# A change to a kernel

A Trainium2 kernel in raw Bass. Each change is traced through the code before it is run; then its result is given, and at the end why.

## The inputs

From the reference program:

~~~python
kernel_name = 'mk_pixart_resid_d2_seqx_r4_76b3ec'
~~~

The reference program's inputs, by name, type and shape:

~~~text
x: float32 [1, 2048, 256]
ctx_1024: float32 [1, 1601, 256]
condB_tau: float32 [1]
fside_BxS2_0: float32 [1, 1601]
condB_pt: float32 [1]
_lenS2: int32 [1]
L0_xcond_Wq: float32 [256, 256]
L0_xcond_bq: float32 [256]
L0_xcond_Wk: float32 [256, 256]
L0_xcond_bk: float32 [256]
L0_xcond_Wv: float32 [256, 256]
L0_xcond_bv: float32 [256]
L0_xcond_Wo: float32 [256, 256]
L0_xcond_bo: float32 [256]
L0_ffn_router_w: float32 [8, 256]
L0_ffn_router_b: float32 [8]
L0_ffn_expert_w: float32 [8, 256, 256]
L0_ffn_expert_b: float32 [8, 256]
L1_xcond_W_a: float32 [256, 256]
L1_xcond_W_c: float32 [256, 512]
L1_ffn_slot_init: float32 [64, 256]
L1_ffn_w1: float32 [512, 128]
L1_ffn_b1: float32 [128]
L1_ffn_w2: float32 [128, 64]
L1_ffn_b2: float32 [64]
L1_ffn_tau: float32 [1]
L1_ffn_Wih: float32 [768, 256]
L1_ffn_Whh: float32 [768, 256]
L1_ffn_bih: float32 [768]
L1_ffn_bhh: float32 [768]
L1_ffn_wq: float32 [256, 64]
L1_ffn_bq: float32 [64]
L1_ffn_wk: float32 [256, 64]
L1_ffn_bk: float32 [64]
L1_ffn_wv: float32 [256, 256]
L1_ffn_bv: float32 [256]
L1_ffn_ln_g: float32 [256]
L1_ffn_ln_b: float32 [256]
L1_ffn_wvp: float32 [256, 256]
L1_ffn_bvp: float32 [256]
L1_ffn_wo: float32 [256, 256]
L1_ffn_bo: float32 [256]
~~~

## The kernel

This version passes the check below. Parts that the changes do not touch are left out, as marked.

~~~python
from contextlib import ExitStack
import concourse.bass as bass
from concourse import mybir
F32 = mybir.dt.float32
BF16 = mybir.dt.bfloat16
I32 = mybir.dt.int32
ALU = mybir.AluOpType
ACT = mybir.ActivationFunctionType
AX = mybir.AxisListType
P = 128
T, D = 2048, 256
S = 1601
H, E = 16, 16
KT = D // P
CT = 512
NC = T // CT
TT = CT // P
HG = 4
NG = H // HG
ST = (S + P - 1) // P
LAST = S - (ST - 1) * P
NX = 8
NE = 2 * TT * NX // 4
W = 256
NS, TOPK = 64, 8
DQ, DH = 64, 128
QUARTERS = 4
SPLIT = (S + QUARTERS - 1) // QUARTERS
QUARTER_START = [min(q * SPLIT, S - SPLIT) for q in range(QUARTERS)]
UNITS = TT * HG * QUARTERS
# ... lines 31 to 34 left out
PART_GROUPS = ((0, 0, 3), (3, 1, 2), (5, 2, 1))
PART_OF_ROW = (0, 1, 2, 0, 1, 0)
K_PARTS = len(PART_OF_ROW)
DELTA_ROW = 96
# ... lines 39 to 69 stand in the diff
    if not (isinstance(value, int) and value <= 0):
        eng.wait_ge(sem, value)
def units_of(k):
# ... lines 73 to 92 left out
    for name, after, lag, hold in JOBS:
# ... lines 94 to 126 left out
def rows_of(st):
    return LAST if st == ST - 1 else P
def build(nc, io):
    with ExitStack() as ctx:
        def sb(name, shape, dt=F32):
            return ctx.enter_context(nc.sbuf_tensor(name, shape, dt))
        def ps(name, shape, dt=F32):
            return ctx.enter_context(nc.psum_tensor(name, shape, dt))
# ... lines 135 to 140 stand in the diff
        kst_raw = sb("k_stack", [P, H * S // 2 + 8])
        kst = kst_raw[:, 0:H * S // 2].bitcast(BF16).rearrange("p (h s) -> p h s", h=H)
        qst = sb("q_stack", [P, NG, HG, CT], BF16)
        v_sb = sb("v_heads", [P, ST, H, 32])
        probs_raw = sb("probs", [P, 2 * HG * CT])
        probs = probs_raw[:].rearrange("p (b h t) -> p b h t", b=2, h=HG)
        ctxT = probs_raw[:, 0:KT * S].rearrange("p (k s) -> p k s", k=KT)
        expert_w = sb("expert_w", [P, KT, NX * D])
        wqkv = expert_w[:].rearrange("p k n -> p (k n)")[:, 0:3 * KT * D]\
# ... lines 150 to 154 left out
        scratch = sb("scratch", [P, CT])
        wo_rows = sb("wo_rows", [P, KT, D])
        alphaT_raw = sb("alphaT", [P, T])
        alphaT = alphaT_raw[0:NS + 1, :]
        xa = sb("xa", [P, TT, D])
        attc_flat = attc_raw[:]
        k_part = [[raw[:, at:at + (S + 1) // 2].bitcast(BF16) for raw, at in places]
                  for places in ([(kst_raw, 3 * HG * S // 2 + a * (S + 1) // 2) for a in range(3)],
                                 [(alphaT_raw, 0), (alphaT_raw, (S + 1) // 2), (attc_raw, 0)])]
        q_part = [raw[:, at:at + 3 * CT // 2].bitcast(BF16).rearrange("p (a t) -> p a t", a=3)
                  for raw, at in ((probs_raw, KT * S), (kst_raw, 3 * HG * S // 2 + 3 * (S + 1) // 2))]
        xb = sb("xb", [P, TT, D])
        xn = sb("xn", [P, TT, D + 1])
        xnT = sb("xnT", [P, KT, CT])
# ... lines 169 to 171 left out
        q32 = work[:].rearrange("p t w -> p (t w)").rearrange("p (m n) -> p m n", m=2)
        rest = work2[:].rearrange("p t w -> p (t w)").rearrange("p (m n) -> p m n", m=2)
        ident = sb("ident", [P, P])
# ... lines 175 to 186 left out
        w1 = sb("w1", [P, 2 * KT, DH])
        w2 = sb("w2", [DH, NS])
        rw = sb("router_w", [P, KT, NX])
        rb = sb("router_b", [P, NX])
# ... lines 191 to 211 stand in the diff
        mxc = sb("mxc", [P, HG * TT])
        mrow = sb("mrow", [HG * TT, 2, P], BF16)
# ... lines 214 to 260 left out
        x_end = probs_raw[:].rearrange("p (a d) -> p a d", d=D)
        ps_e = [ps(f"ps_e{i}", [P, CT]) for i in range(2)]
# ... lines 263 to 271 stand in the diff
            max_ready max_taken mx_ready
            qk_ready exp_done pv_done o_taken
# ... lines 274 to 280 left out
        ctx_loaded = [sem(f"ctx_loaded{i}") for i in range(ST // 3)]
        w_loaded = [sem(f"w_loaded{i}") for i in range(3)]
        q_stored = [sem(f"q_stored{i}") for i in range(2)]
        k_loaded = [sem(f"k_loaded{g}") for g in range(NG)]
        q_loaded = [sem(f"q_loaded{g}") for g in range(NG)]
        m_loaded = [sem(f"m_loaded{g}") for g in range(NG)]
        x_start = [sem(f"x_start{i}") for i in range(2)]
# ... lines 288 to 295 left out
        def wait_filled(eng, job, c):
            eng.wait_ge(bank_filled[JOB[job, c] % 2], JOB[job, c] // 2 + 1)
        def taken(ins, job, c):
            ins.then_inc(bank_taken[JOB[job, c] % 2], 1)
        def wait_taken(eng, job, c):
            eng.wait_ge(bank_taken[JOB[job, c] % 2], JOB[job, c] // 2 + 1)
        block = ctx.enter_context(nc.Block())
        const_loads = [
# ... lines 304 to 308 left out
            (rb[:], io["router_b"].partition_broadcast(P)),
            (bo0[:], io["L0_bo"].partition_broadcast(P)),
            (b2[:], io["b2"].partition_broadcast(P)),
# ... lines 312 to 319 stand in the diff
            (wqs, io["wq"].rearrange("(k p) n -> p k n", p=P)), (wks, io["wk"].rearrange("(k p) n -> p k n", p=P)),
            (wvs, io["wv"].rearrange("(k p) n -> p k n", p=P)), (wvps, io["wvp"].rearrange("(k p) n -> p k n", p=P)),
            (wos, io["wo"].rearrange("(k p) n -> p k n", p=P)),
            (wvpT, io["wvpT"].rearrange("(k p) n -> p k n", p=P)), (slot_cols, io["slot_cols"]),
            (b_ih, io["bih"].partition_broadcast(NS)), (b_hh, io["bhh"].partition_broadcast(NS)),
            (b_v, io["bv"].partition_broadcast(NS)), (slot0, io["slot_init"]), (svo[NS:NS + 1, :], io["L1_bo"].unsqueeze(0)), (b_qk[:, 0:1], io["bq"].rearrange("(p a) -> p a", a=1)),
# ... lines 326 to 332 stand in the diff
            kind, i, m = BLOCKS[b]
            if kind == "K":
                return k_part[m][a][:, k_cols[i][0]:k_cols[i][0] + k_cols[i][1]]
            return q_part[m][:, a, :]
        def v_psum(i):
# ... lines 338 to 343 stand in the diff
                    src = q_parts[part, HG * E * g:HG * E * (g + 1), chunk * CT:chunk * CT + CT]
                    eng.dma_start(qst[16 * (j + i):16 * (j + i) + 16, g, :, :], src.rearrange("(e h) t -> e h t", h=HG))\
                       .then_inc(q_loaded[g], 16)
        @block.sync
        def _(sp):
            def load_w(i, name):
                sp.dma_start(wqkv[:, i], io[name].rearrange("(k p) n -> p k n", p=P)).then_inc(w_loaded[i], 16)
            def load_ctx(i):
                at_col, n = k_cols[i]
# ... lines 353 to 427 stand in the diff
            for k in range(KT):
                sp.dma_start(expert_w[:, k, :], io["expert_wT"][k]).then_inc(s["ld_expert"], 16)
            def store_x3(c):
                sp.wait_ge(s["x3_ready"], c + 1)
                sp.dma_start(x3_dram[:, c * TT:c * TT + TT, :], xres[:]).then_inc(s["x3_stored"], 16)
# ... lines 433 to 439 stand in the diff
                            store_x3(c - 1)
                            sp.wait_ge(s["x3_stored"], 16 * c)
                        sp.dma_start(xres[:], x_dram[:, c * TT:c * TT + TT, :]).then_inc(s["x_loaded"], 16)
# ... lines 443 to 446 left out
            for dst, src in slot_loads:
                sp.dma_start(dst, src).then_inc(s["ld_slot"], 16)
# ... lines 449 to 455 left out
            for g in range(NG):
                sp.wait_ge(q_loaded[g], 96 * (NC + (g < 3)))
            sp.wait_ge(m_loaded[0], 32 * (NC + 1))
            sp.wait_ge(s["out_stored"], 16 * NC)
        @block.gpsimd
        def _(pool):
# ... lines 462 to 464 left out
            pool.memset(ones_sb, 1.0).then_inc(s["consts_set"], 1)
            pool.memset(xn[:, :, D:D + 1], 1.0)
            pool.memset(slot_acc[:], 0.0)
            pool.memset(v_sb[:, :, :, E:32], 1.0).then_inc(s["v_ones_set"], 1)
# ... lines 469 to 473 left out
            def shift():
# ... lines 475 to 478 left out
                pool.tensor_tensor(off[:], mean_2[:], mean_2[:], ALU.add).then_inc(s["off_ready"], 1)
            def scale_shift(i):
                pool.drain()
                if i:
                    pool.wait_ge(s["xn_ready"], i)
                rsqrt(i + 1)
                pool.drain()
                shift()
            def rest_of(b):
                n = block_cols(b)
                pool.wait_ge(s["blk_parts"], b - 1)
                pool.wait_ge(s["blk_hi"], b + 1)
                pool.tensor_tensor(rest[:, b % 2, 0:n], q32[:, b % 2, 0:n], part(b, 0), ALU.subtract).then_inc(s["blk_rest"], 1)
            def low_of(b):
                n = block_cols(b)
# ... lines 494 to 510 stand in the diff
                    rest_of(BLOCK[step])
                if step[0] == "P":
# ... lines 513 to 519 stand in the diff
                    .then_inc(s["xres_ready"], 1)
                for i in range(1, 4):
# ... lines 522 to 525 left out
            pool.tensor_scalar(small[:, 9:10], small[:, 8:9], 1e-5, None, ALU.add)
            pool.drain()
# ... lines 528 to 555 stand in the diff
                if kind == "P":
                    block_mid(BLOCK[args])
                if kind == "C":
# ... lines 559 to 567 stand in the diff
                    need(act, s["xnT_psum"], i)
                    for t in range(TT):
                        last = act.activation(xn[:, t, 0:D], (xa, xb)[i % 2][:, t, :], ACT.Identity, bias=off[:, t:t + 1],
                                              scale=rstd[:, t:t + 1])
                    last.then_inc(s["xn_ready"], 1)
                if kind == "T":
                    act.wait_ge(s["xnT_psum"], args[0] + 1)
                    act.copy(xnT[:], ps_m[:, RING:RING + 2, :]).then_inc(s["xnT_ready"], 1)
                if kind == "M":
                    act.wait_ge(s["masks_ready"], 2)
                    act.activation(gauss[:], iota_w[:], ACT.Exp, scale=-1.0 / 128.0).then_inc(s["gauss_ready"], 1)
                if kind == "X":
                    act.wait_ge(s["win_psum"], 2)
                    act.copy(win_v[:], ps_o[:].rearrange("p (k w) -> p k w", k=KT)).then_inc(s["win_copied"], 1)
# ... lines 582 to 586 left out
            def exp(c, k, h):
                n = rows_of(k % ST)
                act.wait_ge(s["qk_ready"], SLOTS * HG * c + HG * k + h + 1)
                act.activation(probs[0:n, k % 2, h, :], ps_e[h % 2][0:n, :], ACT.Exp).then_inc(s["exp_done"], 1)
            def take_o(c, g):
                act.wait_ge(s["pv_done"], SLOTS * c + ST * (g + 1))
                if NG * c + g:
                    wait_filled(act, "o", NG * c + g - 1)
                act.copy(o_raw[:], ps_o[:]).then_inc(s["o_taken"], 1)
# ... lines 596 to 655 left out
            def chunk(c):
                work = begin(behind(c - 1)) if c else None
                for k in range(SLOTS):
                    g, st = k // ST, k % ST
# ... lines 660 to 678 left out
        def _(pe):
            def project(b):
# ... lines 681 to 692 stand in the diff
                    if k == 0:
                        yield
                mm.then_inc(s["blk_psum"], 1)
            def window_keys():
                pe.wait_ge(s["ld_encwin"], 16)
# ... lines 698 to 705 left out
            def window_values():
                pe.wait_ge(s["v_taken"], ST)
# ... lines 708 to 715 left out
            def max_unit(u, c, j):
                g, n1 = j % NG, NG * c + j
                t, h, q = u // (QUARTERS * HG), (u // QUARTERS) % HG, u % QUARTERS
# ... lines 719 to 725 stand in the diff
                          start=True, stop=True).then_inc(s["max_ready"], 1)
            def max_rows(n1):
                pe.wait_ge(s["mx_ready"], n1 + 1)
                bank_free(pe, "m", n1)
                filled(pe.transpose(bank("m", n1)[0:HG * TT, 0:P], mxc[:], ident[:]), "m", n1)
            def step(kind, *args):
# ... lines 732 to 736 left out
                if kind == "T":
                    i = args[0]
                    pe.wait_ge(s["xn_ready"], i + 1)
                    if i == 2:
                        pe.wait_ge(s["hb_ready"], 1)
# ... lines 742 to 747 left out
                if kind == "V":
                    i = args[0]
                    n = rows_of(i)
                    pe.wait_ge(w_loaded[1], 16)
                    pe.wait_ge(ctx_loaded[N_COLS - 1], 16)
# ... lines 753 to 756 left out
                    mm.then_inc(s["v_psum"], 1)
                if kind == "M":
                    pe.wait_ge(s["ld_const"], N_CONST)
# ... lines 760 to 780 stand in the diff
                    if at == v:
                        step(*now)
# ... lines 783 to 786 left out
            pe.wait_ge(s["blk_hi"], N_BLOCKS)
            def pv(c, k):
                g, st = k // ST % NG, k % ST
# ... lines 790 to 810 left out
            def slot_state():
                pe.wait_ge(s["ld_slot"], 16 * len(slot_loads))
                product(ps_e[0][0:NS, :], slotT, whhT[:, :, 0:2 * D], last=False)
                product(ps_e[1][0:NS, 0:D], slotT, whhT[:, :, 2 * D:3 * D]).then_inc(s["p_gh"], 1)
# ... lines 815 to 970 left out
            def chunk(c):
                work = begin(behind(c - 1)) if c else None
                for k in range(SLOTS):
                    g, st = k // ST, k % ST
# ... lines 975 to 977 left out
                    for h in range(HG):
                        need(pe, s["exp_done"], HG * SLOTS * c + HG * k + h - 1)
                        pe.matmul(ps_e[h % 2][0:n, :], kst[0:ROWS, HG * g + h, P * st:P * st + n],
                                  qst[0:ROWS, g, h, :], start=True, stop=True).then_inc(s["qk_ready"], 1)
# ... lines 982 to 1015 left out
            pe.matmul(ps_x[0:NS, 0:NS], qkT[:, 0, :], qkT[:, 1, :], start=True, stop=True).then_inc(s["p_lg"], 1)
            keep_warm(1, ps_m[:, 0, :])
            pe.wait_ge(s["p_attn"], 1)
            pe.transpose(ps_x[0:NS, P:P + NS], att_s, ident[0:NS, 0:NS]).then_inc(s["p_attT_ps"], 1)
# ... lines 1020 to 1025 left out
            product(ps_m[0:NS, 2, 0:D], sT, wvo, first=False).then_inc(s["p_svo"], 1)
            keep_warm(1, ps_m[:, 0, :])
            pe.wait_ge(s["p_svo_sb"], 1)
            for c in range(NC):
                if c >= 2:
                    pe.wait_ge(s["out_ready"], c - 1)
                for t in range(TT):
                    mm = pe.matmul(ps_m[:, 2 * (c % 2) + t // 2, D * (t % 2):D * (t % 2) + D],
                                   alphaT[:, CT * c + P * t:CT * c + P * t + P], svo, start=True, stop=True)
                mm.then_inc(s["out_psum"], 1)
# ... lines 1036 to 1048 stand in the diff
                dve.tensor_scalar(tau[:, 2:3], cond_tau, scale, None, ALU.mult)
                dve.tensor_scalar(win_f[:, 2:3], cond_pt, -float(W // 2), 0.0, ALU.add, ALU.max)
                dve.tensor_copy(win_f[:, 4:5], win_i[:, 0:1])
# ... lines 1052 to 1059 left out
                dve.tensor_copy(win_i[:, 1:2], win_f[:, 3:4]).then_inc(s["masks_ready"], 1)
                dve.tensor_scalar(rtau[:, 0:1], rtau[:, 0:1], 0.1, None, ALU.add)
                dve.drain()
# ... lines 1063 to 1077 stand in the diff
                dve.tensor_scalar(gauss[:], iota_w[:], win_f[:, 6:7], None, ALU.is_le)
                dve.tensor_scalar(iota_w[:], iota_w[:], cond_pt, None, ALU.subtract)
# ... lines 1080 to 1083 left out
                dve.tensor_tensor(iota_w[:], iota_w[:], iota_w[:], ALU.mult).then_inc(s["masks_ready"], 1)
# ... lines 1085 to 1098 left out
            def take_max(u, n1):
                t, h, q = u // (QUARTERS * HG), (u // QUARTERS) % HG, u % QUARTERS
                dve.wait_ge(s["max_ready"], UNITS * n1 + u + 1)
# ... lines 1102 to 1108 left out
            def max_out(n1):
                wait_filled(dve, "m", n1)
# ... lines 1111 to 1114 left out
            def step(kind, *args):
                if kind in "KQ" and BLOCK[(kind, *args)] < EARLY:
                    split(BLOCK[(kind, *args)])
                if kind == "L":
                    i = args[0]
# ... lines 1120 to 1137 stand in the diff
                                      keep[:].unsqueeze(1).broadcast_to((P, KT, W)), ALU.mult).then_inc(s["win_masked"], 1)
                    dve.wait_ge(s["gauss_ready"], 1)
                    dve.tensor_tensor(enc_win[:], enc_win[:], gauss[:].unsqueeze(1).broadcast_to((P, KT, W)), ALU.mult)\
# ... lines 1141 to 1151 left out
                    max_out(0)
            def normalise(n):
# ... lines 1154 to 1160 stand in the diff
                at = HG * E * (n % NG)
                taken(dve.tensor_tensor(att[:, :, at:at + HG * E].rearrange("p t (j e) -> p t j e", j=HG), turned[:, :, :, 0:E],
# ... lines 1163 to 1177 left out
            def behind(c):
# ... lines 1179 to 1198 left out
                dve.tensor_tensor(lg8[:], lg8[:], top, ALU.subtract).then_inc(s["lg8_ready"], 1)
# ... lines 1200 to 1309 left out
            def chunk(c):
                work = begin(behind(c - 1)) if c else None
                for k in range(SLOTS):
                    g, st = k // ST, k % ST
# ... lines 1314 to 1337 left out
            dve.tensor_scalar(vec, slot_acc[:, 0:D], small[:, 1:2], None, ALU.mult).then_inc(s["p_si"], 1)
            def copy_T(ready, done):
                dve.wait_ge(s[ready], 1)
                dve.tensor_copy(sT, ps_x[:, 0:KT * NS].rearrange("p (k n) -> p k n", k=KT)).then_inc(s[done], 1)
            copy_T("p_siT_ps", "p_siT")
            dve.wait_ge(s["p_gi"], 1)
            dve.tensor_tensor(rz, ps_e[0][0:NS, :], b_ih[:, 0:2 * D], ALU.add).then_inc(s["p_rz"], 1)
# ... lines 1345 to 1349 left out
            dve.tensor_tensor(gate_n, gate_n, hid_n, ALU.add).then_inc(s["p_npre"], 1)
# ... lines 1351 to 1355 left out
            dve.tensor_tensor(s_new, s_new, gate_n, ALU.add).then_inc(s["p_snew"], 1)
# ... lines 1357 to 1360 left out
            dve.tensor_tensor(comm, ps_m[0:NS, 3, 0:D], b_v, ALU.add).then_inc(s["p_qkT"], 1)
# ... lines 1362 to 1364 left out
            dve.tensor_scalar(small[:, 2:3], small[:, 4:5], -(DQ ** -0.5), None, ALU.mult).then_inc(s["p_nmax"], 1)
# ... lines 1366 to 1368 left out
            dve.tensor_scalar(att_s, att_s, small[:, 5:6], None, ALU.mult).then_inc(s["p_attn"], 1)
            dve.wait_ge(s["p_attT_ps"], 1)
            dve.tensor_copy(att_sT, ps_x[0:NS, P:P + NS]).then_inc(s["p_attT"], 1)
# ... lines 1372 to 1378 left out
            dve.tensor_scalar(y_ln, y_ln, small[:, 7:8], small[:, 10:11], ALU.subtract, ALU.mult).then_inc(s["p_y"], 1)
# ... lines 1380 to 1383 left out
            for c in range(NC):
                dve.wait_ge(s["out_psum"], c + 1)
                tok = x_end[:, TT * c:TT * c + TT, :].rearrange("p (b a) d -> p b (a d)", b=2)
                dve.tensor_tensor(tok, tok, ps_m[:, 2 * (c % 2):2 * (c % 2) + 2, :], ALU.add).then_inc(s["out_ready"], 1)
def kernel(**inputs):
# ... lines 1389 to 1391 left out
    from concourse.bass_utils import run_bass_kernel_spmd
    x = {k: np.asarray(v) for k, v in inputs.items()}
# ... lines 1394 to 1406 stand in the diff
        "slot_init": x["L1_ffn_slot_init"], "slot_initT": x["L1_ffn_slot_init"].T,
        "w1": x["L1_ffn_w1"], "b1": x["L1_ffn_b1"], "w2": x["L1_ffn_w2"], "b2": x["L1_ffn_b2"],
# ... lines 1409 to 1419 left out
    io = {k: nc.dram_tensor(f"in_{k}", a.shape, _mybir.dt.from_np(a.dtype), kind="ExternalInput").ap() for k, a in arrays.items()}
    io["out"] = nc.dram_tensor("out_0", (T, D), _mybir.dt.float32, kind="ExternalOutput").ap()
# ... lines 1422 to 1424 left out
~~~

## The check

Each version is built for the chip and then run in the instruction-level simulator with its race detector on. The run must end, and the outputs must be finite and agree with the reference within bounds. A version can fail by a data race, a semaphore race, a deadlock, NaN or inf, wrong values, a read of memory that it has not written, or a refusal by the build. The simulator fills memory that was never written with NaN and refuses most reads of bytes that still belong to an earlier tile.

## Change 1, to the kernel above

~~~diff
--- before.py
+++ after.py
@@ -39,31 +39,38 @@
 MAX_ROW = 99
 ROWS = 101
 N_COLS = (S + CT - 1) // CT
-BLOCKS = ([("K", i, 0) for i in range(N_COLS)] + [("Q", 0, 0), ("Q", 0, 1)] + [("K", i, 1) for i in range(N_COLS)]
+BLOCKS = ([("K", i, 0) for i in range(N_COLS)] + [("Q", 0, 0)] + [("K", i, 1) for i in range(N_COLS)] + [("Q", 0, 1)]
           + [("Q", i, m) for i in range(1, NC) for m in range(2)])
 BLOCK = {block: b for b, block in enumerate(BLOCKS)}
-EARLY = N_COLS + 2
-V_EARLY = 8
-START = [("D",), ("C",), ("L", 0), ("K", 0, 0), ("K", 1, 0), ("N", 0), ("K", 2, 0), ("T", 0), ("K", 3, 0), ("Q", 0, 0), ("Q", 0, 1)]
+EARLY = N_COLS + 1
+V_EARLY = 5
+HALVES = ((0, 2 * CT, 1), (2 * CT, S, N_COLS - 1))
+GATHER_SP, GATHER_ACT = (0, 4, 2), (1, 5, 3)
+START = [("D",), ("L", 0), ("C",), ("K", 0, 0), ("N", 0), ("S",), ("K", 1, 0), ("T", 0), ("K", 2, 0), ("K", 3, 0), ("G", 0),
+         ("Q", 0, 0), ("G", 1), ("g",)]
 START += [("V", i) for i in range(V_EARLY)]
 BESIDE = []
-PIECES = ([[("K", 0, 1)], [("F",)], [("V", 8)], [("P", "K", 0, 1), ("K", 1, 1)], [("F",)], [("V", 9)], [("P", "K", 1, 1), ("K", 2, 1)],
-           [("F",)], [("V", 10)], [("P", "K", 2, 1), ("K", 3, 1), ("F",)], [("T", 1), ("P", "K", 3, 1)], [("V", 11)]]
-          + [[("Q", 1, 0)], [("F",)], [("P", "Q", 1, 0), ("Q", 1, 1)], [("F",), ("M",)], [("V", 12)], [("T", 2), ("P", "Q", 1, 1)]]
-          + [[("Q", 2, 0)], [("F",)], [("W",)], [("F",)], [("P", "Q", 2, 0), ("Q", 2, 1)], [("F",)], [("T", 3), ("P", "Q", 2, 1)]]
+PIECES = ([[("K", 0, 1)], [("F",)], [("V", 5)], [("P", "K", 0, 1), ("K", 1, 1)], [("F",)], [("V", 6)], [("P", "K", 1, 1), ("K", 2, 1)],
+           [("F",)], [("V", 7)], [("P", "K", 2, 1), ("K", 3, 1), ("F",)], [("V", 8)], [("T", 1), ("P", "K", 3, 1)]]
+          + [[("Q", 0, 1)], [("F",)], [("V", 9)], [("P", "Q", 0, 1), ("Q", 1, 0)], [("F",)], [("V", 10)], [("P", "Q", 1, 0), ("Q", 1, 1)],
+             [("F",), ("M",)], [("T", 2), ("P", "Q", 1, 1)]]
+          + [[("Q", 2, 0)], [("F",)], [("V", 11)], [("P", "Q", 2, 0), ("Q", 2, 1)], [("F",)], [("W",)], [("F",)], [("V", 12)],
+             [("T", 3), ("P", "Q", 2, 1)]]
           + [[("Q", 3, 0)], [("F",)], [("X",)], [("F",)], [("P", "Q", 3, 0), ("Q", 3, 1)], [("F",)]])
+SPACE = 2
+WARM = 10
 for i, piece in enumerate(PIECES):
-    BESIDE += [(1 + 12 * i // 5, step) for step in piece]
+    BESIDE += [(SPACE * i, step) for step in piece]
     for step in piece:
         if step[0] == "T":
-            BESIDE += [(12 * i // 5 - 11, ("L", step[1])), (12 * i // 5 - 4, ("N", step[1]))]
+            BESIDE += [(max(SPACE * i - 15, 0), ("L", step[1])), (SPACE * i - 7, ("N", step[1]))]
         if step[0] == "V":
-            BESIDE += [(3 + 12 * i // 5, ("v", step[1]))]
+            BESIDE += [(SPACE * i + 1, ("v", step[1]))]
         if step[0] == "M":
-            BESIDE += [(12 * i // 5 - 6, ("U",)), (3 + 12 * i // 5, ("u",))]
+            BESIDE += [(SPACE * i - 8, ("U",)), (SPACE * i + 2, ("u",))]
         if step[0] == "W":
-            BESIDE += [(6 + 12 * i // 5, ("w",))]
-BESIDE += [(76, ("P", "Q", 3, 1))]
+            BESIDE += [(SPACE * i + 5, ("w",))]
+BESIDE += [(SPACE * len(PIECES) + 2, ("P", "Q", 3, 1)), (UNITS + 8, ("m",))]
 BESIDE.sort(key=lambda step: step[0])
 NEVER = 1 << 20
 def need(eng, sem, value):
@@ -135,6 +142,7 @@
         def sem(name):
             return ctx.enter_context(nc.semaphore(name))
         q_parts = nc.dram_tensor("q_parts", (3, D, T + CT), BF16, kind="Internal").ap()
+        d_parts = nc.dram_tensor("d_parts", (3, ST * P), BF16, kind="Internal").ap()
         x3_dram = nc.dram_tensor("x3", (T, D), F32, kind="Internal").ap().rearrange("(a p) d -> p a d", p=P)
         x_dram = io["x"].rearrange("(a p) d -> p a d", p=P)
         xres = sb("xres", [P, TT, D])
@@ -191,21 +199,20 @@
         rank = sb("rank", [P, NX])
         eb = sb("expert_b_tiles", [TT * NX, TT, D])
         bo0 = sb("bo0", [P, D])
-        bv0 = scratch[:, 0:D]
+        bv_rows = scratch[:, 0:KT * P].rearrange("p (k t) -> p k t", k=KT)
         b2 = sb("b2", [P, NS])
         b1 = sb("b1", [P, 1])
         hbias = sb("hbias", [P, 1])
         slotT = sb("slotT", [P, KT, NS])
         slot_mean = sb("slot_mean", [P, KT])
-        cond = sb("cond", [P, 2 * KT + 3])
+        cond = sb("cond", [P, 3 * KT + 3])
         qk_bias = cond[:, 0:2 * KT].rearrange("p (i k) -> p i k", i=2)
         cond_tau, cond_pt, slot_tau = (cond[:, 2 * KT + i:2 * KT + i + 1] for i in range(3))
+        bv_cols = cond[:, 2 * KT + 3:3 * KT + 3]
         tau = sb("tau", [P, 4])
         rtau = sb("rtau", [P, 2])
-        q_flat = qst[:].rearrange("p g h t -> p (g h t)")
-        delta3 = q_flat[0:H, 0:3 * S].rearrange("p (a s) -> p a s", a=3)
-        delta_a = q_flat[0:H, 3 * S + 1:5 * S + 1].bitcast(F32)
-        delta_b = expert_w[:].rearrange("p k n -> p (k n)")[0:H, 3 * KT * D:3 * KT * D + S]
+        delta_a, delta_b = sb("delta", [ST, P]), sb("delta_rest", [ST, P])
+        delta3 = sb("delta_parts", [ST, 3, P], BF16)
         aT = work2[:].rearrange("p (k a) w -> p k (a w)", k=KT)
         ones_sb = xres[:].rearrange("p t d -> p (t d)")[0:H, :].bitcast(BF16)
         mx = sb("mx", [P, QUARTERS, HG * TT])
@@ -263,9 +270,9 @@
         ps_m = ps("ps_m", [P, RING + 2, CT])
         ps_o = ps("ps_o", [P, CT])
         ps_x = ps_m[:, RING + 1, :]
-        names = """ld_const ld_early ld_cond ld_encwin ld_expert ld_delta ld_delta_k ld_ones ld_fill ld_k ld_slot
+        names = """ld_const ld_early ld_cond ld_encwin ld_expert ld_delta delta_stored ld_delta_k ld_ones ld_fill ld_k ld_slot
             x_loaded x3_stored x_end_loaded
-            fills_set consts_set v_ones_set q0_copied delta_hi delta_parts window_start masks_ready
+            fills_set consts_set v_ones_set wq_scaled q0_copied delta_hi delta_parts window_start masks_ready
             blk_psum blk_hi blk_rest blk_mid blk_parts v_psum v_taken
             var_ready rstd_ready off_ready xn_ready xnT_psum xnT_ready
             win_psum win_copied win_masked win_scaled gauss_ready hb_psum hb_ready mean_ready
@@ -312,8 +319,8 @@
             (b1[:], io["b1"].rearrange("(p a) -> p a", a=1)),
             (slotT[:], io["slot_initT"].rearrange("(k p) n -> p k n", p=P)),
             (wa, io["L1_W_aT"].rearrange("(k p) n -> p k n", p=P)),
+            (wo_rows[:], io["L0_WoT"].rearrange("(k p) n -> p k n", p=P)),
         ]
-        wo_loads = [(wo_rows[:], io["L0_WoT"].rearrange("(k p) n -> p k n", p=P))]
         eb_loads = [(eb[NX * t:NX * t + NX, t, :], io["expert_b"]) for t in range(TT)]
         slot_loads = [
             (wihT, io["WihT"].rearrange("(k p) n -> p k n", p=P)), (whhT, io["WhhT"].rearrange("(k p) n -> p k n", p=P)),
@@ -326,7 +333,7 @@
             (b_qk[:, 1:2], io["bk"].rearrange("(p a) -> p a", a=1)),
         ]
         N_CONST = 16 * len(const_loads)
-        N_FILL = 16 * (len(wo_loads) + len(eb_loads))
+        N_FILL = 16 * len(eb_loads)
         k_cols = [(i * CT, min(CT, S - i * CT)) for i in range((S + CT - 1) // CT)]
         N_BLOCKS = len(BLOCKS)
         def part(b, a):
@@ -338,6 +345,22 @@
             return ps_m[0:rows_of(i), i % RING, 0:D] if i < V_EARLY else ps_o[0:rows_of(i), 0:D]
         def block_cols(b):
             return k_cols[BLOCKS[b][1]][1] if BLOCKS[b][0] == "K" else CT
+        def k_loads(g):
+            return K_PARTS * (2 if g == 0 else 1) + (g == 3)
+        def move_k(eng, g, rows, first_col=0, end_col=S):
+            m, first = g * HG // (P // E), g * HG % (P // E)
+            for j in rows:
+                eng.dma_start(kst[16 * j:16 * j + 16, HG * g:HG * g + HG, first_col:end_col],
+                              k_part[m][PART_OF_ROW[j]][E * first:E * (first + HG), first_col:end_col]).then_inc(k_loaded[g], 16)
+        def move_q(eng, g, rows):
+            m, first = g * HG // (P // E), g * HG % (P // E)
+            for j in rows:
+                part = [a for start, a, copies in PART_GROUPS for _ in range(copies)][j]
+                eng.dma_start(qst[16 * j:16 * j + 16, g, :, :], q_part[m][E * first:E * (first + HG), part, :])\
+                   .then_inc(q_loaded[g], 16)
+        def load_m(eng, g):
+            for a in range(2):
+                eng.dma_start(qst[MAX_ROW + a:MAX_ROW + a + 1, g, :, :], mrow[:, a, :]).then_inc(m_loaded[g], 16)
         def load_q(eng, g, chunk):
             for j, part, n in PART_GROUPS:
                 for i in range(n):
@@ -353,75 +376,64 @@
                 sp.dma_start(ctxT[:, :, at_col:at_col + n],
                              io["ctxT"].rearrange("(k p) s -> p k s", p=P)[:, :, at_col:at_col + n])\
                   .then_inc(ctx_loaded[i], 16)
+            sp.dma_start(xa[:], x_dram[:, 0:TT, :]).then_inc(x_start[0], 16)
             load_w(0, "L0_WkT")
             load_ctx(0)
-            sp.dma_start(xa[:], x_dram[:, 0:TT, :]).then_inc(x_start[0], 16)
-            for i in range(1, N_COLS):
+            load_ctx(1)
+            load_w(2, "L0_WqT")
+            for i in range(2, N_COLS):
                 load_ctx(i)
-            load_w(2, "L0_WqT")
             load_w(1, "L0_WvT")
+            sp.dma_start(xb[:], x_dram[:, TT:2 * TT, :]).then_inc(x_start[1], 16)
             sp.wait_ge(s["consts_set"], 1)
-            for r in (MAX_ROW, MAX_ROW + 1):
-                sp.dma_start(kst[r:r + 1, 0:3 * HG, :], ones_sb[0:3 * HG, 0:S]).then_inc(s["ld_k"], 16)
-            for g in range(NG):
-                sp.dma_start(qst[DELTA_ROW:DELTA_ROW + 3, g, :, :], ones_sb[0:3, :]).then_inc(s["ld_ones"], 16)
+            sp.dma_start(kst[MAX_ROW:MAX_ROW + 2, 0:3 * HG, :], ones_sb[0:2, 0:S].unsqueeze(1).broadcast_to((2, 3 * HG, S)))\
+              .then_inc(s["ld_k"], 16)
+            sp.dma_start(qst[DELTA_ROW:DELTA_ROW + 3, :, :, :].rearrange("p g h t -> p g (h t)"),
+                         ones_sb[0:3, :].unsqueeze(1).broadcast_to((3, NG, HG * CT))).then_inc(s["ld_ones"], 16)
             sp.wait_ge(s["delta_parts"], 1)
-            for a in range(3):
-                sp.dma_start(kst[DELTA_ROW + a:DELTA_ROW + a + 1, 0:3 * HG, :], delta3[0:3 * HG, a, :])\
-                  .then_inc(s["ld_delta_k"], 16)
-            def gather_k(g):
-                m, first = g * HG // (P // E), g * HG % (P // E)
-                sp.wait_ge(s["blk_parts"], BLOCK["K", N_COLS - 1, m] + 1)
-                for j, a in enumerate(PART_OF_ROW):
-                    sp.dma_start(kst[16 * j:16 * j + 16, HG * g:HG * g + HG, :], k_part[m][a][E * first:E * (first + HG), 0:S])\
-                      .then_inc(k_loaded[g], 16)
-            def first_q(g):
-                m, first = g * HG // (P // E), g * HG % (P // E)
-                sp.wait_ge(s["blk_parts"], BLOCK["Q", 0, m] + 1)
-                for j, a, copies in PART_GROUPS:
-                    for i in range(copies):
-                        sp.dma_start(qst[16 * (j + i):16 * (j + i) + 16, g, :, :], q_part[m][E * first:E * (first + HG), a, :])\
-                          .then_inc(q_loaded[g], 16)
+            sp.dma_start(d_parts.rearrange("a (p s) -> p a s", s=P), delta3[:]).then_inc(s["delta_stored"], 16)
+            sp.wait_ge(s["delta_stored"], 16)
+            sp.dma_start(kst[DELTA_ROW:DELTA_ROW + 3, 0:3 * HG, :], d_parts[:, 0:S].unsqueeze(1).broadcast_to((3, 3 * HG, S)))\
+              .then_inc(s["ld_delta_k"], 16)
             def store_q(i, m):
                 sp.wait_ge(s["blk_parts"], BLOCK["Q", i, m] + 1)
                 sp.dma_start(q_parts[:, P * m:P * m + P, CT * i:CT * i + CT].rearrange("a p n -> p a n"), q_part[m])\
                   .then_inc(q_stored[m], 16)
-            def load_m(g):
-                for a in range(2):
-                    sp.dma_start(qst[MAX_ROW + a:MAX_ROW + a + 1, g, :, :], mrow[:, a, :]).then_inc(m_loaded[g], 16)
-            gather_k(0)
-            sp.wait_ge(s["ld_delta_k"], 48)
-            first_q(0)
-            sp.dma_start(xb[:], x_dram[:, TT:2 * TT, :]).then_inc(x_start[1], 16)
+            rows = range(K_PARTS)
+            for first_col, end_col, last_block in HALVES:
+                sp.wait_ge(s["blk_parts"], BLOCK["K", last_block, 0] + 1)
+                move_k(sp, 0, GATHER_SP, first_col, end_col)
+            sp.wait_ge(s["blk_parts"], BLOCK["Q", 0, 0] + 1)
+            move_q(sp, 0, GATHER_SP)
+            move_q(sp, 1, rows)
+            store_q(0, 0)
             sp.wait_ge(s["xnT_ready"], 1)
             sp.dma_start(xa[:], x_dram[:, 2 * TT:3 * TT, :]).then_inc(x_start[0], 16)
             for dst, src in const_loads:
                 sp.dma_start(dst, src).then_inc(s["ld_const"], 16)
-            gather_k(1)
-            first_q(1)
-            first_q(2)
-            for m in range(KT):
-                store_q(0, m)
+            move_k(sp, 1, rows)
             sp.wait_ge(s["xnT_ready"], 2)
             sp.dma_start(xb[:], x_dram[:, 3 * TT:4 * TT, :]).then_inc(x_start[1], 16)
-            gather_k(2)
+            sp.wait_ge(s["blk_parts"], BLOCK["Q", 0, 1] + 1)
+            store_q(0, 1)
+            move_q(sp, 2, rows)
             for i in range(1, NC):
                 for m in range(KT):
                     store_q(i, m)
-            wait_taken(sp, "m", 0)
-            load_m(0)
+            move_k(sp, 2, rows)
             for m in range(KT):
                 sp.wait_ge(q_stored[m], 16 * NC)
             sp.dma_start(q_parts[:, :, T:T + CT], q_parts[:, :, 0:CT]).then_inc(s["q0_copied"], 16)
             for g in range(2):
-                sp.wait_ge(k_loaded[g], 16 * K_PARTS)
+                sp.wait_ge(k_loaded[g], 16 * k_loads(g))
             for g in range(3):
                 sp.wait_ge(q_loaded[g], 96)
-            sp.wait_ge(s["ld_k"], 32)
-            gather_k(3)
+            sp.wait_ge(s["ld_k"], 16)
+            sp.wait_ge(s["ld_delta_k"], 16)
+            move_k(sp, 3, rows)
             sp.dma_start(kst[DELTA_ROW:ROWS, 3 * HG:4 * HG, :], kst[DELTA_ROW:ROWS, 0:HG, :]).then_inc(k_loaded[3], 16)
             sp.wait_ge(s["fills_set"], 1)
-            for dst, src in wo_loads + eb_loads:
+            for dst, src in eb_loads:
                 sp.dma_start(dst, src).then_inc(s["ld_fill"], 16)
             sp.wait_ge(s["q0_copied"], 16)
             sp.wait_ge(s["blk_psum"], N_BLOCKS)
@@ -433,7 +445,7 @@
             def chunk_loads(c, behind):
                 for g in range(NG):
                     wait_taken(sp, "m", NG * c + g + 1)
-                    load_m((g + 1) % NG)
+                    load_m(sp, (g + 1) % NG)
                     load_q(sp, (g + 3) % NG, c if g == 0 else c + 1)
                     if g == NG - 1:
                         if behind:
@@ -494,17 +506,11 @@
                 pool.drain()
                 pool.wait_ge(s["blk_mid"], b - EARLY + 1)
                 pool.tensor_tensor(part(b, 2), rest[:, b % 2, 0:n], part(b, 1), ALU.subtract).then_inc(s["blk_parts"], 1)
+            scale_shift(0)
             pool.wait_ge(s["window_start"], 1)
             w0 = pool.value_load(win_i[0:1, 1:2], min_val=0, max_val=S - W)
             pool.dma_start(enc_win[:], io["ctxT"].rearrange("(k p) s -> p k s", p=P)[:, :, bass.ds(w0, W)])\
                 .then_inc(s["ld_encwin"], 16)
-            scale_shift(0)
-            pool.wait_ge(s["delta_hi"], 1)
-            pool.tensor_tensor(delta_b, delta_a, delta3[:, 0, :], ALU.subtract)
-            pool.drain()
-            pool.tensor_copy(delta3[:, 1, :], delta_b)
-            pool.drain()
-            pool.tensor_tensor(delta3[:, 2, :], delta_b, delta3[:, 1, :], ALU.subtract).then_inc(s["delta_parts"], 1)
             pool.memset(eb[:], 0.0).then_inc(s["fills_set"], 1)
             for _, step in BESIDE:
                 if step[0] in "KQ":
@@ -513,7 +519,7 @@
                     low_of(BLOCK[step[1:]])
                 if step[0] == "L":
                     scale_shift(step[1])
-            pool.wait_ge(s["ld_const"], N_CONST)
+            pool.wait_ge(s["hb_ready"], 1)
             def behind(c):
                 pool.wait_ge(s["x_loaded"], 16 * (c + 1))
                 pool.tensor_tensor(xres[:], xres[:], bo0[:].unsqueeze(1).broadcast_to((P, TT, D)), ALU.add)\
@@ -528,28 +534,34 @@
             pool.tensor_tensor(small[:, 10:11], small[:, 9:10], neg_half[0:NS, 0:1], ALU.pow).then_inc(s["p_rstd"], 1)
         @block.scalar
         def _(act):
-            act.dma_start(delta_a, io["fside"].partition_broadcast(H)).then_inc(s["ld_delta"], 16)
+            act.dma_start(delta_a[:], io["fside"]).then_inc(s["ld_delta"], 16)
             act.dma_start(cond[:], io["cond"]).then_inc(s["ld_cond"], 16)
             act.dma_start(win_i[:, 0:1], io["lenS2"].partition_broadcast(P)).then_inc(s["ld_cond"], 16)
-            for dst, src in ((ident[:], io["c_ident"]), (bv0[:], io["L0_bv"].partition_broadcast(P))):
-                act.dma_start(dst, src).then_inc(s["ld_early"], 16)
+            act.dma_start(ident[:], io["c_ident"]).then_inc(s["ld_early"], 16)
             def block_hi(b):
                 kind, i, m = BLOCKS[b]
                 n = block_cols(b)
-                bias, scale = (qk_bias[:, 1, :], 1.0) if kind == "K" else (qk_bias[:, 0, :], tau[:, 2:3])
+                bias = qk_bias[:, kind == "K", m:m + 1]
                 act.wait_ge(s["blk_psum"], b + 1)
-                need(act, s["blk_rest"], b - 1)
-                act.activation(q32[:, b % 2, 0:n], ps_e[b % 2][:, 0:n], ACT.Identity, bias=bias[:, m:m + 1], scale=scale)
+                if b >= EARLY:
+                    act.wait_ge(s["blk_rest"], b - 1)
+                    act.activation(q32[:, b % 2, 0:n], ps_e[b % 2][:, 0:n], ACT.Identity, bias=bias)
                 if kind == "Q":
                     need(act, q_stored[m], 16 * i)
                     if i == 1:
                         for g in range(NG // KT * m, min(NG // KT * m + NG // KT, 3)):
                             act.wait_ge(q_loaded[g], 96)
                 act.activation(part(b, 0), ps_e[b % 2][:, 0:n], ACT.Identity,
-                               bias=bias[:, m:m + 1], scale=scale).then_inc(s["blk_hi"], 1)
+                               bias=bias).then_inc(s["blk_hi"], 1)
             def block_mid(b):
                 act.wait_ge(s["blk_rest"], b + 1)
                 act.copy(part(b, 1), rest[:, b % 2, 0:block_cols(b)]).then_inc(s["blk_mid"], 1)
+            def take_v(st):
+                n = rows_of(st)
+                if st == 0:
+                    act.wait_ge(s["v_ones_set"], 1)
+                act.wait_ge(s["v_psum"], st + 1)
+                act.copy(v_sb[0:n, st, :, 0:E], v_psum(st).rearrange("p (h e) -> p h e", h=H)).then_inc(s["v_taken"], 1)
             def step(kind, *args):
                 if kind in "KQ":
                     block_hi(BLOCK[(kind, *args)])
@@ -559,9 +571,21 @@
                     act.wait_ge(s["masks_ready"], 1)
                 if kind == "D":
                     act.wait_ge(s["ld_delta"], 16)
-                    act.activation(delta3[:, 0, :], delta_a, ACT.Identity, scale=E ** -0.5)
+                    act.activation(delta3[:, 0, :], delta_a[:], ACT.Identity, scale=E ** -0.5)
                     act.drain()
-                    act.activation(delta_a, delta_a, ACT.Identity, scale=E ** -0.5).then_inc(s["delta_hi"], 1)
+                    act.activation(delta_a[:], delta_a[:], ACT.Identity, scale=E ** -0.5).then_inc(s["delta_hi"], 1)
+                if kind == "G":
+                    first_col, end_col, last_block = HALVES[args[0]]
+                    act.wait_ge(s["blk_parts"], BLOCK["K", last_block, 0] + 1)
+                    move_k(act, 0, GATHER_ACT, first_col, end_col)
+                if kind == "g":
+                    act.wait_ge(s["blk_parts"], BLOCK["Q", 0, 0] + 1)
+                    move_q(act, 0, GATHER_ACT)
+                if kind == "m":
+                    wait_taken(act, "m", 0)
+                    load_m(act, 0)
+                if kind == "v" or kind == "V" and args[0] < V_EARLY:
+                    take_v(args[0])
                 if kind == "N":
                     i = args[0]
                     act.wait_ge(s["off_ready"], i + 1)
@@ -681,12 +705,13 @@
                 kind, i, m = BLOCKS[b]
                 at_col, n = k_cols[i] if kind == "K" else (0, CT)
                 src, w = (ctxT, 0) if kind == "K" else (xnT, 2)
-                pe.wait_ge(w_loaded[w], 16)
                 if kind == "K":
+                    pe.wait_ge(w_loaded[w], 16)
                     pe.wait_ge(ctx_loaded[i], 16)
                 else:
+                    pe.wait_ge(s["wq_scaled"], 1)
                     pe.wait_ge(s["xnT_ready"], i + 1)
-                need(pe, s["blk_hi"], b - 1)
+                need(pe, s["blk_rest" if b < EARLY + 2 else "blk_hi"], b - 1)
                 for k in range(KT):
                     mm = pe.matmul(ps_e[b % 2][:, 0:n], wqkv[:, w, k, P * m:P * m + P], src[:, k, at_col:at_col + n],
                                    start=(k == 0), stop=(k == KT - 1))
@@ -719,7 +744,7 @@
                 if u == 0:
                     pe.wait_ge(q_loaded[j % NG], 96 * (c + j // NG + 1))
                     if n1 < NG:
-                        pe.wait_ge(k_loaded[n1], 16 * (K_PARTS + (n1 == 3)))
+                        pe.wait_ge(k_loaded[n1], 16 * k_loads(n1))
                 need(pe, s["max_taken"], UNITS * n1 + u + 1 - RING)
                 pe.matmul(ps_m[:, (UNITS * n1 + u) % RING, 0:SPLIT], qst[0:MAX_ROW, g, h, P * t:P * t + P],
                           kst[0:MAX_ROW, HG * g + h, QUARTER_START[q]:QUARTER_START[q] + SPLIT],
@@ -760,21 +785,26 @@
                     pe.wait_ge(s["mean_ready"], 1)
                     pe.wait_ge(s["xnT_ready"], 2)
                     for k in range(KT):
-                        mm = pe.matmul(ps_x[:, 0:1], w1[:, KT + k, :], slot_mean[:, k:k + 1],
-                                       start=(k == 0), stop=(k == KT - 1))
+                        pe.matmul(ps_x[:, 0:1], w1[:, KT + k, :], slot_mean[:, k:k + 1],
+                                  start=(k == 0), stop=(k == KT - 1))
+                    for k in range(KT):
+                        mm = pe.matmul(ps_x[:, W:W + D], bv_rows[:, k, :], wo_rows[:, k, :], start=(k == 0), stop=(k == KT - 1))
                     mm.then_inc(s["hb_psum"], 1)
             def finish():
                 while under_way:
                     next(under_way.pop(), None)
             under_way = []
+            pe.wait_ge(s["consts_set"], 1)
+            for _ in range(WARM):
+                pe.matmul(ps_o[:], ones_sb[:, 0:P], ones_sb[:, 0:CT], start=True, stop=True)
             for now in START:
                 if now == ("T", 0):
-                    pe.wait_ge(s["ld_early"], 32)
+                    pe.wait_ge(s["ld_early"], 16)
                 step(*now)
                 finish()
-            pe.wait_ge(s["ld_k"], 32)
-            pe.wait_ge(s["ld_delta_k"], 48)
-            pe.wait_ge(s["ld_ones"], 16 * NG)
+            pe.wait_ge(s["ld_k"], 16)
+            pe.wait_ge(s["ld_delta_k"], 16)
+            pe.wait_ge(s["ld_ones"], 16)
             pe.wait_ge(s["v_taken"], V_EARLY)
             for v in range(UNITS + LEAD):
                 for at, now in BESIDE:
@@ -1036,13 +1066,22 @@
         @block.vector
         def _(dve):
             def split(b):
+                kind, i, m = BLOCKS[b]
                 n = block_cols(b)
                 dve.wait_ge(s["blk_hi"], b + 1)
-                dve.tensor_tensor(rest[:, b % 2, 0:n], q32[:, b % 2, 0:n], part(b, 0), ALU.subtract).then_inc(s["blk_rest"], 1)
+                dve.scalar_tensor_tensor(out=rest[:, b % 2, 0:n], in0=ps_e[b % 2][:, 0:n], scalar=qk_bias[:, kind == "K", m:m + 1],
+                                         in1=part(b, 0), op0=ALU.add, op1=ALU.subtract).then_inc(s["blk_rest"], 1)
                 dve.drain()
                 dve.tensor_copy(part(b, 1), rest[:, b % 2, 0:n])
                 dve.drain()
                 dve.tensor_tensor(part(b, 2), rest[:, b % 2, 0:n], part(b, 1), ALU.subtract).then_inc(s["blk_parts"], 1)
+            def split_delta():
+                dve.wait_ge(s["delta_hi"], 1)
+                dve.tensor_tensor(delta_b[:], delta_a[:], delta3[:, 0, :], ALU.subtract)
+                dve.drain()
+                dve.tensor_copy(delta3[:, 1, :], delta_b[:])
+                dve.drain()
+                dve.tensor_tensor(delta3[:, 2, :], delta_b[:], delta3[:, 1, :], ALU.subtract).then_inc(s["delta_parts"], 1)
             def condition():
                 dve.wait_ge(s["ld_cond"], 32)
                 scale = E ** -0.5
@@ -1063,15 +1102,11 @@
                 dve.tensor_copy(win_f[:, 7:8], win_i[:, 1:2]).then_inc(s["window_start"], 1)
                 dve.reciprocal(rtau[:, 1:2], rtau[:, 0:1])
                 dve.drain()
-            def take_v(st):
-                n = rows_of(st)
-                dve.wait_ge(s["v_psum"], st + 1)
-                v_in, bias = (a.rearrange("p (h e) -> p h e", h=H) for a in (v_psum(st), bv0[0:n, :]))
-                dve.tensor_tensor(v_sb[0:n, st, :, 0:E], v_in, bias, ALU.add).then_inc(s["v_taken"], 1)
             def masks():
                 dve.wait_ge(s["ld_const"], N_CONST)
                 dve.tensor_scalar(iota_w[:], iota_w[:], win_f[:, 7:8], None, ALU.add)
                 dve.tensor_reduce(slot_mean[:], slotT[:], AX.X, ALU.add)
+                dve.tensor_copy(bv_rows, bv_cols.unsqueeze(2).broadcast_to((P, KT, P)))
                 dve.drain()
                 dve.tensor_scalar(slot_mean[:], slot_mean[:], 1.0 / NS, None, ALU.mult).then_inc(s["mean_ready"], 1)
                 dve.tensor_scalar(keep[:], iota_w[:], win_f[:, 5:6], None, ALU.is_ge)
@@ -1120,18 +1155,19 @@
                     dve.wait_ge(x_start[i % 2], 16 * (i // 2 + 1))
                     need(dve, s["off_ready"], i)
                     stats((xa, xb)[i % 2])
-                if kind == "v" or kind == "V" and args[0] < V_EARLY:
-                    if args[0] == 0:
-                        dve.wait_ge(s["v_ones_set"], 1)
-                        dve.wait_ge(s["ld_early"], 32)
-                    take_v(args[0])
+                if kind == "D":
+                    split_delta()
                 if kind == "C":
                     condition()
+                if kind == "S":
+                    dve.wait_ge(w_loaded[2], 16)
+                    dve.tensor_scalar(wqkv[:, 2], wqkv[:, 2], tau[:, 2:3], None, ALU.mult).then_inc(s["wq_scaled"], 1)
                 if kind == "U":
                     masks()
                 if kind == "u":
                     dve.wait_ge(s["hb_psum"], 1)
-                    dve.tensor_tensor(hbias[:], ps_x[:, 0:1], b1[:], ALU.add).then_inc(s["hb_ready"], 1)
+                    dve.tensor_tensor(hbias[:], ps_x[:, 0:1], b1[:], ALU.add)
+                    dve.tensor_tensor(bo0[:], bo0[:], ps_x[:, W:W + D], ALU.add).then_inc(s["hb_ready"], 1)
                 if kind == "w":
                     dve.wait_ge(s["win_psum"], 1)
                     dve.tensor_tensor(win_k[:], ps_x[:].rearrange("p (k w) -> p k w", k=KT),
@@ -1154,7 +1190,7 @@
                 wait_filled(dve, "o", n)
                 if n == 0:
                     for g in range(2, NG):
-                        dve.wait_ge(k_loaded[g], 16 * (K_PARTS + (g == 3)))
+                        dve.wait_ge(k_loaded[g], 16 * k_loads(g))
                 turned = bank("o", n).rearrange("p (t j e) -> p t j e", t=TT, j=HG)
                 dve.reciprocal(z_inv[:], turned[:, :, :, E])
                 dve.drain()
@@ -1394,13 +1430,14 @@
     def by_rows(a):
         return a.reshape(NG, HG, E, -1).transpose(0, 2, 1, 3).reshape(a.shape)
     arrays = {
-        "x": x["x"][0], "ctxT": x["ctx_1024"][0].T, "fside": x["fside_BxS2_0"][0],
+        "x": x["x"][0], "ctxT": x["ctx_1024"][0].T, "fside": np.pad(x["fside_BxS2_0"][0], (0, ST * P - S)).reshape(ST, P),
         "lenS2": x["_lenS2"],
         "cond": np.concatenate([by_rows(x["L0_xcond_bq"]).reshape(KT, P).T, by_rows(x["L0_xcond_bk"]).reshape(KT, P).T]
-                               + [np.broadcast_to(x[name], (P, 1)) for name in ("condB_tau", "condB_pt", "L1_ffn_tau")], axis=1),
+                               + [np.broadcast_to(x[name], (P, 1)) for name in ("condB_tau", "condB_pt", "L1_ffn_tau")]
+                               + [x["L0_xcond_bv"].reshape(KT, P).T], axis=1),
         "L0_WqT": by_rows(x["L0_xcond_Wq"]).T, "L0_WkT": by_rows(x["L0_xcond_Wk"]).T, "L0_WvT": x["L0_xcond_Wv"].T,
         "L0_WoT": x["L0_xcond_Wo"].T,
-        "L0_bv": x["L0_xcond_bv"], "L0_bo": x["L0_xcond_bo"],
+        "L0_bo": x["L0_xcond_bo"],
         "router_wT": x["L0_ffn_router_w"].T, "router_b": x["L0_ffn_router_b"],
         "expert_wT": x["L0_ffn_expert_w"].transpose(2, 0, 1).reshape(KT, P, NX * D), "expert_b": x["L0_ffn_expert_b"],
         "L1_W_aT": x["L1_xcond_W_a"].T, "L1_W_cT": x["L1_xcond_W_c"].T,
~~~

### Trace

1. The diff in order.
 - BLOCKS, EARLY, V_EARLY, START, PIECES: Q(0,1) leaves START and goes after K(3,1); EARLY 6→5, V_EARLY 8→5; steps S, G, g, m are added.
 - BESIDE spacing becomes SPACE=2.
 - `d_parts` DRAM; `bv_rows` in scratch; `cond` 7→9 columns; delta tensors leave qst and expert_w for their own SBUF.
 - Semaphores `delta_stored`, `wq_scaled`; wo_rows moves to const_loads.
 - move_k, move_q, load_m helpers; SP order; broadcast DMAs with counts of 16.
 - Pool: scale_shift(0) first, delta work removed, `hb_ready` wait.
 - ACT: block_hi without q32 for b<5, take_v, half of group 0's gathers.
 - PE: waits in project, the bv product in M, warm matmuls on ps_o.
 - DVE: split reads ps_e, split_delta, S, bo0 update.
 - Host arrays: padded fside, cond with bv.

2. Block numbering. K(0..3,0) are 0..3, Q(0,0) is 4, K(0..3,1) are 5..8, Q(0,1) is 9, Q(1,0) is 10. PIECES issues K(0,1), K(1,1), K(2,1), K(3,1), Q(0,1), Q(1,0) in that order, which agrees.

3. Is a ps_e bank overwritten while split reads it? project(b) does `need(pe, s["blk_rest" if b < EARLY + 2 else "blk_hi"], b - 1)`. For b=2 this is blk_rest≥1, so split(0) has read ps_e[0]. For b=6 it is blk_rest≥5, covering block 4. For b=7 it is blk_hi≥6, and block 5 was read by ACT alone, both activations before the increment. ACT and DVE do not share the bank in time: split waits `blk_hi, b + 1`.

4. Can Pool's blk_rest increment for block 5 precede DVE's for block 4? rest_of(5) waits blk_hi≥6. ACT reaches block 5 only after START's `("g",)`, which waits blk_parts≥5, so split(4) is complete. Ordered.

5. Delta. fside is padded to 13×128=1664; delta_a is [13,128]; `d_parts` (3,1664) viewed as p a s is (13,3,128), matching delta3. SP waits delta_parts, stores, waits delta_stored 16, then reads 1601 columns broadcast to (3,12,1601), the shape of kst[96:99, 0:12]. The counts of 16 for ld_k, ld_delta_k and ld_ones each match one DMA.

6. Gather counts. Group 0: six rows times two halves is 12 DMAs, and `k_loads(0)` is 12, so 192. q_loaded[0] gets three DMAs from SP and three from ACT, 96. Waits ask for full totals. The Trainium skill's DMA page says only the full 16 per DMA shows that data landed, and these waits ask for that.

7. bv moved to the output bias. cond is 2+2+3+2=9 columns; bv_cols is 7:9. masks copies bv_rows before the drain and before mean_ready, which M waits for; M also waits N_CONST, now including wo_rows. Two start groups share ps_x's bank, but the first is closed, and by the Trainium skill's PSUM page first_mm clears bits, not data. T(2) waits hb_ready, which follows DVE's reads of ps_x. Pool waits hb_ready before bo0. Normalised probabilities sum to one, so the algebra holds.

8. wq scaling: S multiplies wqkv[:,2] by tau after w_loaded[2]; Q projections wait wq_scaled. C precedes S on DVE and condition ends with a drain. Closed. The warm matmuls wait consts_set, and ps_o is next written by V(5) on the same engine.

9. ACT's "m" sits at 72, before ("P","Q",3,1) at 2·36+2=74. It waits for DVE taking m 0, which needs PE's max units on group 0. Q(3,1)'s block_hi is at 68, before it. The printed lines show no cycle.

10. Now the moved Q(0,1) and its operand. xnT is `sb("xnT", [P, KT, CT])`, one chunk. project takes `src, w = (ctxT, 0) if kind == "K" else (xnT, 2)` with at_col 0 for Q, so the chunk read is whatever xnT holds. Before the change Q(0,0) and Q(0,1) both stood in START, ahead of T(1).

11. Piece indices by hand: 0 K(0,1), 1 F, 2 V5, 3 P/K(1,1), 4 F, 5 V6, 6 P/K(2,1), 7 F, 8 V7, 9 P/K(3,1)/F, 10 V8, 11 T(1)/P, 12 Q(0,1). So T(1) runs at 22 and Q(0,1) at 24. L(1) at 7 and N(1) at 15 put chunk 1 into xn; T(1) transposes it. ACT at T(1): `act.wait_ge(s["xnT_psum"], args[0] + 1)` then `act.copy(xnT[:], ps_m[:, RING:RING + 2, :]).then_inc(s["xnT_ready"], 1)`. That writes chunk 1 over chunk 0.

12. Does anything order PE's Q(0,1) reads against that copy? project waits `s["xnT_ready"], i + 1` with i=0, so ≥1, met since T(0). Its other wait is blk_hi≥8 for b=9: blocks 0..7, whose last, K(2,1), is at 12 on ACT, ahead of T(1). wq_scaled is old. Between 22 and 24 PE runs max units that wait on max_taken from DVE, and DVE's printed steps do not wait for ACT's T. ACT's copy does not wait for blk_psum 10. Neither direction is ordered. The omitted part of PE's T branch (lines 742–747) is not visible, but the printed waits in project cannot supply it.

13. Values in each case. If the copy lands first, Q(0,1) is projected from chunk 1's tokens, so heads 8–15 of queries 0–511 use wrong tokens. If PE is first, the values are chunk 0's, still unordered. Q(1,0) and Q(1,1) wait xnT_ready≥2 and read chunk 1 properly; T(2) follows Q(1,1). Only Q(0,1) is misplaced.

14. Weighing. The unordered pair is ACT's write of xnT for T(1) and PE's read of xnT for Q(0,1). It is present on every schedule, and the race detector should meet it during the run before outputs are compared. Wrong values would follow if the pair happened to be ordered by an omitted line. The forecast is a data race.

Verdict before the run: it fails with a data race (chance of passing: 4 in 100).

### Result

The version failed with a data race.

~~~text
RaceCondition: Single-core race (core 0)
WRITE(xnT) without proper synchronization with prior op READ(xnT) which is PE instruction #87, but this WRITE is only synchronized with PE instructions through #84.
Prior Instruction I-2996 :  PE Matmult wait:S[blk_hi]>=8 out=[dt.float32@ps_e1_set:[[512, 128], [1, 512]]] in=[dt.float32@xnT_set:[[1024, 128], [1, 512]], dt.float32@expert_w_set+1152:[[4096, 128], [1, 128]]] start_tensor_calc=True stop_tensor_calc=False tile_size=(128, 128) tile_position=(0, 0) 
Current Instruction I-641 : ACT TensorCopy wait:S[xnT_psum]>=2 out=[dt.float32@xnT_set:[[1024, 128], [1, 1024]]] in=[dt.float32@ps_m_set+1536:[[2560, 128], [1, 1024]]]  update:S[xnT_ready]++1
~~~

## Trying a fix

Steps 10 to 12 found it. The message's READ, PE #87 waiting `blk_hi` >= 8, starts Q(0,1); ACT I-641 is T(1)'s copy, whose `xnT_psum` >= 2 covers PE only through #84. The new PIECES order must finish Q(0,1) before T(1), and keep T(1) before Q(1,0).

~~~diff
--- before.py
+++ after.py
@@ -52,6 +52,6 @@
 BESIDE = []
 PIECES = ([[("K", 0, 1)], [("F",)], [("V", 5)], [("P", "K", 0, 1), ("K", 1, 1)], [("F",)], [("V", 6)], [("P", "K", 1, 1), ("K", 2, 1)],
-           [("F",)], [("V", 7)], [("P", "K", 2, 1), ("K", 3, 1), ("F",)], [("V", 8)], [("T", 1), ("P", "K", 3, 1)]]
-          + [[("Q", 0, 1)], [("F",)], [("V", 9)], [("P", "Q", 0, 1), ("Q", 1, 0)], [("F",)], [("V", 10)], [("P", "Q", 1, 0), ("Q", 1, 1)],
+           [("F",)], [("V", 7)], [("P", "K", 2, 1), ("K", 3, 1), ("F",)], [("V", 8)], [("P", "K", 3, 1)]]
+          + [[("Q", 0, 1)], [("F",)], [("V", 9)], [("T", 1), ("P", "Q", 0, 1), ("Q", 1, 0)], [("F",)], [("V", 10)], [("P", "Q", 1, 0), ("Q", 1, 1)],
              [("F",), ("M",)], [("T", 2), ("P", "Q", 1, 1)]]
           + [[("Q", 2, 0)], [("F",)], [("V", 11)], [("P", "Q", 2, 0), ("Q", 2, 1)], [("F",)], [("W",)], [("F",)], [("V", 12)],
~~~

T(1) moves from 22 to 30, behind Q(0,1)'s F at 26, so `xnT_psum` >= 2 now covers its reads. Q(1,0) follows T(1) and waits `xnT_ready` >= 2. L(1) falls at 15, N(1) at 23, before L(2) at 25 and N(2) at 33. The 36 pieces and later positions stay. PE may wait at 30, but no cycle shows. The main risk is another fault of this large change that the race hid. Chance of passing: 82 in 100.

The patched version passed the check.

The run confirms that T(1) behind Q(0,1) removes the race and that no second fault shows in the simulator; the patched version was not run on a chip. PE's handling of F and the place where its T step raises `xnT_psum` stand in left-out lines; the pass bears out the try's reading of them. The patch cures the fault and keeps Q(0,1) out of START. It gives up the eight slots between T(1) at 22 and Q(1,0) at 30: both now stand at 30. T(2) and T(3) already follow their Q blocks.

## Why change 1 failed

The rule comes from the code: every Q block that reads the old chunk must be ordered before the T copy that refills `xnT`. Two things, among others, can do so. PE can run the block before the transposes whose increment the copy waits for, or ACT can pass that block's `act.wait_ge(s["blk_psum"], b + 1)` before the copy. The first kernel had both, with Q(0,1) in START.

A chip could be harmed: the Trainium skill's architecture page calls unsynchronised access to one memory a real hazard, and a copy landing first gives heads 8 to 15 of queries 0 to 511 chunk 1's tokens.

The trace in hindsight. The forecast of a data race was right; steps 10 to 12 decided it.

Step 14 is false in "Wrong values would follow if the pair happened to be ordered": that holds only with the copy first. With PE's read first, chunk 0 is read, as step 13 says.

Step 12 left T's omitted lines open; the message settles that they order nothing here. The pass of the patched version, which keeps the other changes, supports the closures of steps 3 to 9 in the simulator only.

To carry over. When a step that reads a single-chunk buffer is moved past the step that refills it, check that the refilling write is ordered after the last read of the old chunk, directly or through other waits; a reader's wait for "at least the old chunk" does not hold the refill back.
